# A change to a kernel

A Trainium2 kernel in raw Bass. Each change is traced through the code before it is run; then its result is given, and at the end why.

## The inputs

From the reference program:

~~~python
kernel_name = 'mk_decoder_postln_d2_seqx_r8_77da6e'
~~~

The reference program's inputs, by name, type and shape:

~~~text
x: float32 [32, 64, 512]
ctx_4096: float32 [32, 64, 512]
L0_attn_Wq: float32 [512, 512]
L0_attn_Wk: float32 [512, 128]
L0_attn_Wv: float32 [512, 128]
L0_attn_Wo: float32 [512, 512]
L0_xattn_Wq: float32 [64, 64]
L0_xattn_bq: float32 [64]
L0_xattn_Wk: float32 [64, 64]
L0_xattn_bk: float32 [64]
L0_xattn_Wv: float32 [64, 64]
L0_xattn_bv: float32 [64]
L0_xattn_Wo: float32 [64, 64]
L0_xattn_bo: float32 [64]
L0_ffn_w_gate: float32 [1376, 512]
L0_ffn_w_up: float32 [1376, 512]
L0_ffn_w_down: float32 [512, 1376]
L1_attn_Wq: float32 [4096, 512]
L1_attn_Wk_down: float32 [256, 512]
L1_attn_Wv_down: float32 [256, 512]
L1_attn_Wk_up: float32 [1024, 256]
L1_attn_Wv_up: float32 [1024, 256]
L1_attn_Wo: float32 [512, 4096]
L1_xattn_Wq: float32 [512, 64]
L1_xattn_Wk: float32 [512, 64]
L1_xattn_Wv: float32 [512, 64]
L1_xattn_Wo: float32 [64, 512]
L1_xattn_bo: float32 [64]
L1_xattn_g: float32 [1, 64, 1]
L1_ffn_gate_qweight: int32 [64, 1376]
L1_ffn_gate_scales: float16 [4, 1376]
L1_ffn_gate_zeros: int32 [4, 172]
L1_ffn_up_qweight: int32 [64, 1376]
L1_ffn_up_scales: float16 [4, 1376]
L1_ffn_up_zeros: int32 [4, 172]
L1_ffn_down_qweight: int32 [172, 512]
L1_ffn_down_scales: float16 [11, 512]
L1_ffn_down_zeros: int32 [11, 64]
~~~

## The kernel

This version passes the check below. Parts that the changes do not touch are left out, as marked.

~~~python
from contextlib import ExitStack
import numpy as np
import concourse.bass as bass
from concourse import mybir
ALU = mybir.AluOpType
ACT = mybir.ActivationFunctionType
AX = mybir.AxisListType
F32 = mybir.dt.float32
F16 = mybir.dt.float16
I32 = mybir.dt.int32
RMAX = bass.bass_isa.ReduceOp.max
P = 128
B, S, D = 32, 64, 512
ROWS = B * S
NT = ROWS // P
DC = D // P
# ... lines 17 to 19 left out
SPLIT = 64.0
SPLIT_WIDE = 8.0
def split_high(nc, out, src, factor=SPLIT):
    return nc.scalar.activation(out, src, ACT.Copy, scale=factor)
def split_low(nc, out, src, high, factor=SPLIT):
    return nc.vector.scalar_tensor_tensor(out, src, factor, high, ALU.mult, ALU.subtract)
class Scope:
# ... lines 27 to 31 left out
    def __exit__(self, *a):
        if self.sems and a[0] is None:
# ... lines 34 to 36 left out
    def sb(self, name, shape, dt=F32):
        return self.stack.enter_context(self.nc.sbuf_tensor(f"{self.name}_{name}", shape, dt))
    def ps(self, name, shape, dt=F32):
        return self.stack.enter_context(self.nc.psum_tensor(f"{self.name}_{name}", shape, dt))
    def sem(self, name):
        self.sems.append(self.nc.alloc_semaphore(f"{self.name}_{name}"))
        return self.sems[-1]
# ... lines 44 to 48 left out
class Norm:
# ... lines 50 to 77 left out
    def normed(self, dve, turn):
        dve.wait_ge(self.rstd_ready, turn)
        dve.wait_ge(self.stored, turn * 16)
        self.nc.vector.tensor_scalar(self.xn[:, :], self.y[:, :], self.mv[:, 0:1], self.rstd[:, :],
                                     ALU.subtract, ALU.mult).then_inc(self.xn_ready, 1)
# ... lines 83 to 93 left out
def attention0(nc, x_in, x_out, wq, wk, wv, wo, k):
    NH, HD, NKV = 32, 16, 8
    NQK = (NH + NKV) * HD
    with Scope(nc, "a0") as s:
# ... lines 98 to 103 left out
        NW = D + 2 * NKV * HD
        full = s.sb("full", [P, DC, NW + D])
        w_all = s.sb("w_all", [P, 2, DC, NW + D], F16)
        xt = s.sb("xt", [P, D])
        xres = s.sb("xres", [P, D])
        xT = s.sb("xT", [P, 2, DC, P], F16)
# ... lines 110 to 123 left out
        oT = s.sb("oT", [P, 2, DC, P], F16)
# ... lines 125 to 165 left out
        with s.block() as block:
            @block.sync
            def _(sp):
# ... lines 169 to 173 left out
                sp.dma_start(full[:, :, 0:n], wq.rearrange("(c p) n -> p c n", p=P)).then_inc(weights, 16)
                sp.dma_start(full[:, :, n:n + P], wk.rearrange("(c p) n -> p c n", p=P)).then_inc(weights, 16)
                sp.dma_start(full[:, :, n + P:n + 2 * P], wv.rearrange("(c p) n -> p c n", p=P)).then_inc(weights, 16)
                sp.dma_start(full[:, :, n + 2 * P:], wo.rearrange("(c p) n -> p c n", p=P)).then_inc(weights, 16)
# ... lines 178 to 306 left out
            def _(act):
                def front_x(turn):
                    act.wait_ge(xt_turned, turn)
                    split_high(nc, xT[:, 0, :, :], ps_t[:, :, :]).then_inc(x_high, 1)
# ... lines 311 to 313 left out
                def hold_values(turn, before=True):
# ... lines 315 to 317 left out
                    nc.scalar.activation(v_hold[:, :, :], ps_qkv[:, NQK:NQK + NKV * HD].rearrange("p (g d) -> p g d", d=HD),
                                         ACT.Copy, scale=SPLIT ** -2).then_inc(v_held, 1)
# ... lines 320 to 325 left out
                def exps(turn, before=True):
# ... lines 327 to 329 left out
                    nc.scalar.activation(pr[:, :, :], sc[:, :, :], ACT.Exp, scale=HD ** -0.5).then_inc(exp_ready, 1)
# ... lines 331 to 333 left out
                def keep_attended(turn):
                    act.wait_ge(o_ready, turn)
                    split_high(nc, oT[:, 0, :, :], ps_t[:, :, :]).then_inc(o_high, 1)
# ... lines 337 to 345 left out
                split_high(nc, w_all[:, 0, :, :], full[:, :, :]).then_inc(w_high, 1)
# ... lines 347 to 364 left out
            def _(dve):
                def x_low(turn):
                    dve.wait_ge(x_high, turn)
                    split_low(nc, xT[:, 1, :, :], ps_t[:, :, :], xT[:, 0, :, :]).then_inc(xT_ready, 1)
                def o_low(turn):
                    dve.wait_ge(o_high, turn)
                    split_low(nc, oT[:, 1, :, :], ps_t[:, :, :], oT[:, 0, :, :]).then_inc(oT_ready, 1)
# ... lines 372 to 401 left out
                def centre(turn):
                    dve.wait_ge(mx_ready, turn)
                    nc.vector.tensor_tensor(sc[:, :, :], sc[:, :, :], mx[:, :].unsqueeze(2).broadcast_to([P, NH, S]),
                                            ALU.subtract).then_inc(centred, 1)
# ... lines 406 to 413 left out
                def normalise(turn):
                    dve.wait_ge(xres_in, turn * 16)
                    dve.wait_ge(proj_ready, turn)
                    nc.vector.scalar_tensor_tensor(norm.y[:, :], ps_y[:, :], SPLIT ** -2, xres[:, :], ALU.mult, ALU.add
# ... lines 418 to 423 left out
                nc.vector.tensor_scalar(cos[:, :], cos[:, :], SPLIT ** -2, None, ALU.mult)
                nc.vector.tensor_scalar(sin[:, :], sin[:, :], SPLIT ** -2, None, ALU.mult).then_inc(tables, 1)
                dve.wait_ge(w_high, 1)
                split_low(nc, w_all[:, 1, :, :], full[:, :, :], w_all[:, 0, :, :]).then_inc(w_ready, 1)
# ... lines 428 to 481 left out
class Quant:
# ... lines 483 to 489 left out
        self.step = s.sem(f"{name}_step")
    def get(self, n):
        return self.par[:, n:n + 1]
    def vector(self, nc, dve):
        step, t = self.step, self.tmp
# ... lines 495 to 506 left out
        nc.vector.tensor_scalar(t[:, 2:3], t[:, 1:2], MAGIC, QMAX, ALU.subtract, ALU.min).then_inc(step, 1)
# ... lines 508 to 515 left out
def cross0(nc, x_in, ctx, x_out, w, k, xq):
# ... lines 517 to 523 left out
    with Scope(nc, "c0") as s:
# ... lines 525 to 580 left out
        with s.block() as block:
# ... lines 582 to 619 left out
            def _(pe):
# ... lines 621 to 648 left out
                def attend(turn, n, scored=None, before=True):
                    for p in range(W):
# ... lines 651 to 656 left out
                        if scored is not None:
# ... lines 658 to 684 left out
            def _(act):
# ... lines 686 to 695 left out
                def exps(turn, n):
                    act.wait_ge(centred, turn + 1)
                    act.wait_ge(wide_ready, turn * 4)
                    nc.scalar.activation(pr[:, :, :, :], dots[:, :, :, :], ACT.Exp, scale=HD ** -0.5).then_inc(exp_ready, 1)
# ... lines 700 to 721 left out
            def _(dve):
# ... lines 723 to 732 left out
                def softmax_a(turn):
# ... lines 734 to 737 left out
                    nc.vector.tensor_tensor(dots[:, :, :, :], ps_dots[:, :, :, :],
                                            mx[:, :, :].unsqueeze(2).broadcast_to([P, 4, W, BH]), ALU.subtract
# ... lines 740 to 864 left out
def ffn0(nc, x_in, x_out, w_gate, w_up, w_down, up_scratch, k, xq):
    with Scope(nc, "f0") as s:
# ... lines 867 to 869 left out
        wd = s.sb("wd", [P, 2, IT, D], F16)
        gq, uq, sq, oq = (Quant(s, s, n, NG * IT) for n in ("gate", "up", "silu", "prod"))
        with Scope(nc, "f0w") as sw:
            wgu = sw.sb("wgu", [P, 2, 2, DC, INTER], F16)
# ... lines 874 to 877 left out
def quantise_weights(nc, w_gate, w_up, w_down, k, ident, m_half, inner, wgu, wd, quants):
    BLK = 32
    with Scope(nc, "f0q") as s:
# ... lines 881 to 885 left out
        scale = s.sb("scale", [P, 2, 64])
# ... lines 887 to 891 left out
        step = s.sem("step")
# ... lines 893 to 900 left out
        with s.block() as block:
# ... lines 902 to 927 left out
            def _(dve):
                def piece(n, rows_, width, base, loaded, turn):
# ... lines 930 to 937 left out
                    nc.vector.tensor_scalar(scale[0:rows_, n, 0:nbk], big[0:rows_, 0:nbk], 1.0 / 7.0, 1e-12, ALU.mult,
                                            ALU.max).then_inc(step, 1)
                    dve.wait_ge(step, base + 2)
                    nc.vector.reciprocal(inv[0:rows_, 0:nbk], scale[0:rows_, n, 0:nbk]).then_inc(step, 1)
                    nc.vector.tensor_scalar(scale_out[0:rows_, n, 0:nbk], scale[0:rows_, n, 0:nbk], SPLIT, None, ALU.mult
# ... lines 943 to 945 left out
                def rest(n, rows_, base, turn, src, dst, flat, nbk):
# ... lines 947 to 952 left out
                    nc.vector.tensor_scalar(flat, flat, MAGIC - 8.0, MAGIC, ALU.max, ALU.subtract).then_inc(step, 1)
# ... lines 954 to 968 left out
            def _(pool):
# ... lines 970 to 975 left out
                def low(t, r0, rows_, n):
                    pool.wait_ge(high_kept, t + 1)
                    at = lambda e: wgu[:, e, :, :, bass.ds(r0, rows_)].rearrange("p m c r -> p (m c) r")
                    nc.gpsimd.tensor_tensor(at(1), whole[:, n, 0:2 * DC * P].rearrange("p (c r) -> p c r", r=P)[:, :, 0:rows_],
                                            at(0), ALU.subtract).then_inc(kept, 1)
# ... lines 981 to 983 left out
                with pool.Fori(1, GU // 2) as j:
                    for n in range(2):
                        low(2 * j + n - 2, (2 * j + n - 2) * P, P, n)
                        scaled(n, P, 2 * D, 2 * j + n + 1)
                low(GU - 3, (GU - 3) * P, P, 0)
                scaled(0, LAST, 2 * D, GU)
                low(GU - 2, (GU - 2) * P, P, 1)
                scaled(1, P, INTER, GU + 1)
                low(GU - 1, (GU - 1) * P, LAST, 0)
                for d in range(DN):
# ... lines 994 to 998 left out
                    nc.gpsimd.tensor_tensor(wd[:, 1, 0:IT - 1, cols], whole[:, t % 2, 0:(IT - 1) * P].rearrange("p (i r) -> p i r", r=P),
                                            wd[:, 0, 0:IT - 1, cols], ALU.subtract)
                    nc.gpsimd.tensor_tensor(wd[0:LAST, 1, IT - 1, cols], whole[0:LAST, t % 2, (IT - 1) * P:IT * P],
                                            wd[0:LAST, 0, IT - 1, cols], ALU.subtract).then_inc(kept, 1)
# ... lines 1003 to 1027 left out
            def _(act):
                def gate_up_piece(n, r0, rows_, turn):
                    act.wait_ge(turned, turn + 2)
                    act.wait_ge(kept, turn)
                    at = lambda b: b[:, n, 0:2 * DC * P].rearrange("p (c r) -> p c r", r=P)[:, :, 0:rows_]
                    nc.scalar.copy(at(whole), at(ps))
# ... lines 1034 to 1050 left out
def gate_up(nc, x_in, up_scratch, ident, xq, wgu, inner, gq, uq, sq):
    SIG = 65536.0
    RU, RT = 4, 3
    with Scope(nc, "f0g") as s:
# ... lines 1055 to 1057 left out
        xqT = s.sb("xqT", [P, 2, DC, ROWS], F16)
        up = s.sb("up", [P, RU, D])
        ps_t = s.ps("ps_t", [P, 2, DC, P])
        ps_w = s.ps("ps_w", [P, 4, D])
# ... lines 1062 to 1084 left out
        with s.block() as block:
# ... lines 1086 to 1101 left out
            def _(pe):
# ... lines 1103 to 1111 left out
                for m, done, kept in ((0, gate_done, gate_kept), (1, up_done, up_kept)):
                    with pe.Fori(0, NG) as g:
                        for it in range(IT):
# ... lines 1115 to 1118 left out
                            for c, a, b in products:
                                mm = pe.matmul(ps_w[0:r, bank, :], wgu[:, a, m, c, it * P:it * P + r],
# ... lines 1121 to 1124 left out
            def _(act):
                with act.Fori(0, NT // 2) as j:
                    for n in range(2):
                        turn = 2 * j + n + 1
                        act.wait_ge(x_turned, turn + 2)
                        split_high(nc, xqT[:, 0, :, bass.ds((turn - 1) * P, P)], ps_t[:, n, :, :]).then_inc(x_high, 1)
                with act.Fori(0, NG) as g:
                    for it in range(IT):
                        r = tile_rows(it)
                        act.wait_ge(gate_done, g * IT + it + 1)
                        nc.scalar.activation(inner[0:r, it, bass.ds(g * D, D)], ps_w[0:r, it % 2, :], ACT.Copy,
                                             scale=SPLIT ** -2).then_inc(gate_kept, 1)
                with act.Fori(0, NG) as g:
                    for it in range(IT):
# ... lines 1139 to 1143 left out
                        nc.scalar.activation(up[0:r, it % RU, :], ps_w[0:r, 2 + it % 2, :], ACT.Copy,
                                             scale=SPLIT ** -2).then_inc(up_kept, 1)
                        act.wait_ge(g_ready, u + 1)
                        before = max((x for x in range(IT) if x % RT == it % RT and x < it), default=None)
                        if before is None:
                            before = max(x for x in range(IT) if x % RT == it % RT) - IT
                        act.wait_ge(silu_ready, u - (it - before) + 1 + RT)
                        nc.scalar.activation(th[0:r, it % RT, :], inner[0:r, it, bass.ds(g * D, D)], ACT.Tanh,
                                             scale=0.5).then_inc(th_ready, 1)
            @block.vector
            def _(dve):
                def low(turn, n):
                    dve.wait_ge(x_high, turn)
                    at = bass.ds((turn - 1) * P, P)
                    split_low(nc, xqT[:, 1, :, at], ps_t[:, n, :, :], xqT[:, 0, :, at]).then_inc(xqT_ready, 1)
                def rounded(turn, n, j):
# ... lines 1160 to 1165 left out
                    nc.vector.tensor_scalar(xr[:, n, :], xr[:, n, :], MAGIC, xq.get(0), ALU.subtract, ALU.mult
# ... lines 1167 to 1169 left out
                with dve.Fori(0, NT // 2 - 1) as j:
                    rounded(2 * j + 2, 1, j)
                    low(2 * j + 1, 0)
                    rounded(2 * j + 3, 0, j + 1)
                    low(2 * j + 2, 1)
                rounded(NT, 1, NT // 2 - 1)
                low(NT - 1, 0)
                low(NT, 1)
# ... lines 1178 to 1188 left out
                with dve.Fori(0, NG) as g:
# ... lines 1190 to 1192 left out
                    def first(it):
# ... lines 1194 to 1200 left out
                        nc.vector.tensor_scalar(part, part, MAGIC, gq.get(0)[0:r], ALU.subtract, ALU.mult).then_inc(g_ready, 1)
# ... lines 1202 to 1215 left out
                    for it in range(IT):
                        first(it)
# ... lines 1218 to 1250 left out
def product(nc, up_scratch, inner, uq, sq, oq):
# ... lines 1252 to 1254 left out
    with Scope(nc, "f0p") as s:
        up = s.sb("up", [P, BUFS, ROWS])
        both = s.sb("both", [P, 1])
# ... lines 1258 to 1272 left out
        with s.block() as block:
# ... lines 1274 to 1288 left out
            def _(act):
                def round_gate(it, r):
                    nc.scalar.activation(gate(it, r), gate(it, r), ACT.Identity, bias=magic[0:r, 0:1], scale=sq.get(1)[0:r]
                                         ).then_inc(g_rounded, 1)
                def round_up(n, it, r, loads):
                    wait_apart(act, up_in[n], loads * 16, held)
                    nc.scalar.activation(up[0:r, n, :], up[0:r, n, :], ACT.Identity, bias=magic[0:r, 0:1],
                                         scale=uq.get(1)[0:r]).then_inc(u_rounded, 1)
                def scale_gate(it, r):
# ... lines 1298 to 1300 left out
                    nc.scalar.activation(gate(it, r), gate(it, r), ACT.Copy, scale=both[0:r, :]).then_inc(g_ready, 1)
# ... lines 1302 to 1322 left out
            def _(dve):
# ... lines 1324 to 1331 left out
                def multiply(n, it, r):
                    dve.wait_ge(g_ready, it + 1)
                    dve.wait_ge(u_clipped, it + 1)
                    nc.vector.scalar_tensor_tensor(gate(it, r), up[0:r, n, :], MAGIC, gate(it, r), ALU.subtract, ALU.mult
# ... lines 1336 to 1364 left out
def down0(nc, x_in, x_out, inner, wd, oq, m_half):
    with Scope(nc, "f0d") as s:
        xres = s.sb("xres", [P, D])
        o = s.sb("o", [P, 2, IT, P])
        op = s.sb("op", [P, 2, 2, IT, P], F16)
        scale = s.sb("scale", [P, 1])
# ... lines 1371 to 1379 left out
        with s.block() as block:
# ... lines 1381 to 1403 left out
            def _(dve):
                def round_(turn, n):
# ... lines 1406 to 1411 left out
                    nc.vector.tensor_scalar(o[:, n, :, :], o[:, n, :, :], MAGIC, scale[:, :], ALU.subtract, ALU.mult
                                            ).then_inc(o_rounded, 1)
                def finish(turn, n):
                    dve.wait_ge(xres_in, turn * 16)
                    dve.wait_ge(y_done, turn + 2)
                    nc.vector.scalar_tensor_tensor(norm.y[:, :], ps_y[:, n, :], 1.0 / (SPLIT * SPLIT_WIDE), xres[:, :],
                                                   ALU.mult, ALU.add).then_inc(norm.y_ready, 1)
                    norm.vector(dve, turn)
                nc.vector.tensor_scalar(scale[:, :], oq.get(0), SPLIT_WIDE, None, ALU.mult).then_inc(scale_ready, 1)
# ... lines 1421 to 1444 left out
            def _(pool):
                def low(turn, n):
                    pool.wait_ge(o_high, turn)
                    nc.gpsimd.tensor_tensor(op[:, n, 1, :, :], o[:, n, :, :], op[:, n, 0, :, :], ALU.subtract).then_inc(o_ready, 1)
                low(1, 0)
                low(2, 1)
                with pool.Fori(0, NT // 2 - 1) as j:
                    norm.root(pool, 2 * j + 1, m_half)
                    low(2 * j + 3, 0)
                    norm.root(pool, 2 * j + 2, m_half)
                    low(2 * j + 4, 1)
                norm.root(pool, NT - 1, m_half)
                norm.root(pool, NT, m_half)
NH1, NKV1, HD1, LAT = 32, 8, 128, 32
STEP = 256
NS = ROWS // STEP
def latent1(nc, x_in, x_out, w, lat_scratch, k):
    with Scope(nc, "a1") as s:
        ident = s.sb("ident", [P, P])
        wq = s.sb("wq", [P, 2, DC, NH1 * HD1], F16)
        wo = s.sb("wo", [P, 2, NH1, D], F16)
        wku = s.sb("wku", [P, 2, NKV1 * HD1])
        wvu = s.sb("wvu", [P, 2, NKV1 * HD1])
        latents(nc, x_in, w, lat_scratch, k, ident, (wq, wo, wku, wvu))
        attend1(nc, x_in, x_out, lat_scratch, k, ident, (wq, wo, wku, wvu))
def latents(nc, x_in, w, lat_scratch, k, ident, weights):
    PIECE = 2048
    with Scope(nc, "l1") as s:
# ... lines 1473 to 1510 left out
        with s.block() as block:
# ... lines 1512 to 1558 left out
            def _(act):
                def split(m):
                    act.wait_ge(piece_in[m % 2], 16 * (m // 2 + 1))
                    split_high(nc, pieces[m][1][0], stage[:, m % 2, :]).then_inc(high_ready, 1)
# ... lines 1563 to 1578 left out
                    ins.then_inc(moved_act, 1)
                    for m in range(per_group * g + 2, per_group * (g + 1)):
                        split(m)
            @block.vector
            def _(dve):
                def split(m):
                    dve.wait_ge(high_ready, m + 1)
                    split_low(nc, pieces[m][1][1], stage[:, m % 2, :], pieces[m][1][0]).then_inc(low_ready, 1)
                for g in range(NG):
                    split(per_group * g)
                    split(per_group * g + 1)
                    if g >= 2:
                        dve.wait_ge(stored[g % 2], 16 * (g // 2))
                    for t in (1, 3):
                        dve.wait_ge(c_done, 4 * g + t + 1)
                        ins = move(nc.vector.tensor_copy, t, g % 2)
                    ins.then_inc(moved_dve, 1)
                    for m in range(per_group * g + 2, per_group * (g + 1)):
                        split(m)
                dve.wait_ge(low_ready, len(pieces))
def attend1(nc, x_in, x_out, lat_scratch, k, ident, weights):
    G, R = NKV1, NH1 // NKV1
    BB = STEP // S
    USES = 2 + 4 + 3 * G
    with Scope(nc, "m1") as s:
        causal = s.sb("causal", [P, S])
        m_half = s.sb("m_half", [P, 1])
        xt = s.sb("xt", [P, 2, D])
        xres = s.sb("xres", [P, 2, D])
        xT = s.sb("xT", [P, 2, DC, STEP], F16)
# ... lines 1609 to 1616 stand in the diff
        ident16 = s.sb("ident16", [P, P], F16)
        mx = s.sb("mx", [P, 2 * BB])
        sm = s.sb("sm", [P, 2 * BB])
        rs = s.sb("rs", [P, 2 * BB])
        pT = s.sb("pT", [P, 2, 2, 2, P], F16)
        aT = s.sb("aT", [P, 2, R, BB, S], F16)
        norm = Norm(nc, s, ahead=2)
        ps_w = s.ps("ps_w", [P, 2, D])
        ps_s = s.ps("ps_s", [P, 2, BB, S])
        ps_p = s.ps("ps_p", [P, 2, 2, 2, P], F16)
        ps_o = s.ps("ps_o", [P, 2, BB // 2, R * S])
        ps_y = s.ps("ps_y", [P, 2, D])
        consts = s.sem("consts")
        xt_in = s.sem("xt_in")
        xres_in = s.sem("xres_in")
        lat_in = s.sem("lat_in")
        w_done = s.sem("w_done")
        w_kept = s.sem("w_kept")
        scores_ready = s.sem("scores_ready")
        masked = s.sem("masked")
        mx_ready = s.sem("mx_ready")
        centred = s.sem("centred")
        exp_ready = s.sem("exp_ready")
        sum_ready = s.sem("sum_ready")
        inv_ready = s.sem("inv_ready")
        ident16_ready = s.sem("ident16_ready")
# ... lines 1643 to 1651 stand in the diff
        x_high = s.sem("x_high")
        a_high = s.sem("a_high")
        aT_ready = s.sem("aT_ready")
        used = s.sem("used")
        wq, wo, wku, wvu = weights
        def first_use(g):
            return 2 if g == 0 else 9 + 3 * (g - 1)
        with s.block() as block:
            @block.sync
            def _(sp):
                sp.dma_start(causal[:, :], k["causal"]).then_inc(consts, 16)
                sp.dma_start(m_half[:, :], k["m_half"]).then_inc(consts, 16)
                def pair(dram, i):
                    return dram[bass.ds(i * STEP, STEP), :].rearrange("(t p) n -> p t n", p=P)
                sp.dma_start(xt[:, :, :], pair(x_in, 0)).then_inc(xt_in, 16)
                sp.dma_start(lat[:, :, :], lat_scratch[:, :, 0:STEP]).then_inc(lat_in, 16)
                sp.dma_start(xres[:, :, :], pair(x_in, 0)).then_inc(xres_in, 16)
                def stores(i):
                    for t in range(2):
                        norm.store(sp, x_out, 2 * i + t, 2 * i + t + 1)
                def load_xt(i):
                    sp.wait_ge(w_done, (i - 1) * USES + 2)
                    sp.dma_start(xt[:, :, :], pair(x_in, i)).then_inc(xt_in, 16)
                def load_lat(i):
                    sp.wait_ge(w_done, i * USES)
                    sp.dma_start(lat[:, :, :], lat_scratch[:, :, bass.ds(i * STEP, STEP)]).then_inc(lat_in, 16)
                load_xt(1)
                with sp.Fori(0, NS - 2) as i:
                    load_lat(i + 1)
                    load_xt(i + 2)
                    stores(i)
                    sp.dma_start(xres[:, :, :], pair(x_in, i + 1)).then_inc(xres_in, 16)
                load_lat(NS - 1)
                stores(NS - 2)
                sp.dma_start(xres[:, :, :], pair(x_in, NS - 1)).then_inc(xres_in, 16)
                stores(NS - 1)
                sp.wait_ge(norm.stored, 16 * (NT + 1))
            @block.tensor
            def _(pe):
                def bank(i, n):
                    pe.wait_ge(w_kept, i * USES + n + 1)
                    return ps_w[:, n % 2, :]
# ... lines 1694 to 1708 left out
                def queries(i, g, rp):
                    if g == 0 and rp == 0:
                        pe.wait_ge(w_kept, i * USES + 4)
                    b = bank(i, first_use(g) + rp)
                    for r in range(2):
                        h = R * g + 2 * rp + r
                        products = [(c, *parts) for c in range(DC) for parts in PARTS]
                        for c, m, n in products:
                            mm = pe.matmul(b[:, r * STEP:(r + 1) * STEP], wq[:, m, c, h * HD1:(h + 1) * HD1],
                                           xT[:, n, c, :], start=(c, m, n) == products[0], stop=(c, m, n) == products[-1])
                    mm.then_inc(w_done, 1)
                def keys(i, g):
                    if g == 0:
                        pe.wait_ge(lat_in, 16 * i + 16)
                    b = bank(i, first_use(g) + 2)
                    for f in range(2):
                        mm = pe.matmul(b[:, 0:STEP], wku[:, f, g * HD1:(g + 1) * HD1], lat[:, f, :],
                                       start=f == 0, stop=f == 1)
                    mm.then_inc(w_done, 1)
                def scores(i, g):
                    pe.wait_ge(w_kept, i * USES + first_use(g) + 3 + 2)
                    for bb in range(BB):
                        for rp in range(2):
                            mm = pe.matmul(ps_s[:, rp, bb, :],
                                           qT[:, g % 2, bb, 2 * rp:2 * rp + 2, :].rearrange("p r q -> p (r q)"),
                                           kT[:, g % 2, bb * S:(bb + 1) * S], start=True, stop=True)
                    mm.then_inc(scores_ready, 1)
                def turn_probs(unit):
                    pe.wait_ge(probs_split, unit)
                    for e in range(2):
                        for t in range(2):
                            for rp in range(2):
                                mm = pe.transpose(ps_p[:, e, t, rp, :], pr_parts[:, e, BB * rp + 2 * t:BB * rp + 2 * t + 2, :]
                                                  .rearrange("p b k -> p (b k)"), ident16[:, :])
# ... lines 1743 to 1754 stand in the diff
                def output(i, g, unit):
                    pe.wait_ge(aT_ready, 2 * unit)
                    if g == 0:
                        pe.wait_ge(norm.y_ready, 2 * i + 2)
                    for t in range(2):
                        products = [(r, *parts) for r in range(R) for parts in PARTS]
                        for r, m, n in products:
                            mm = pe.matmul(ps_y[:, t, :], aT[:, m, r, 2 * t:2 * t + 2, :].rearrange("p b q -> p (b q)"),
                                           wo[:, n, R * g + r, :], start=g == 0 and (r, m, n) == products[0],
                                           stop=g == G - 1 and (r, m, n) == products[-1])
                    mm.then_inc(used, 1)
                def step(i, more=True):
                    for g in range(G):
                        unit = i * G + g + 1
                        if g < G - 1:
                            queries(i, g + 1, 0)
                        elif more:
                            turn_x(i + 1)
                        if g > 0:
                            output(i, g - 1, unit - 1)
                        turn_probs(unit)
                        if g < G - 1:
                            queries(i, g + 1, 1)
                            keys(i, g + 1)
                        elif more:
                            queries(i + 1, 0, 0)
                            queries(i + 1, 0, 1)
                            keys(i + 1, 0)
                        attend(i, g, unit)
                        if g < G - 1:
                            scores(i, g + 1)
                        elif more:
                            scores(i + 1, 0)
                            values(i + 1)
                    output(i, G - 1, unit)
                pe.wait_ge(ident16_ready, 1)
                turn_x(0)
                queries(0, 0, 0)
                queries(0, 0, 1)
                keys(0, 0)
                scores(0, 0)
                values(0)
                with pe.Fori(0, NS - 1) as i:
                    step(i)
                step(NS - 1, more=False)
            @block.scalar
            def _(act):
                def keep(i, n, dst, src, scale=1.0):
                    act.wait_ge(w_done, i * USES + n + 1)
                    nc.scalar.activation(dst, src(ps_w[:, n % 2, :]), ACT.Copy, scale=scale).then_inc(w_kept, 1)
                def keep_x(i):
                    for t in range(2):
                        act.wait_ge(w_done, i * USES + t + 1)
                        split_high(nc, xT[:, 0, :, t * P:(t + 1) * P], ps_w[:, t, :].rearrange("p (c r) -> p c r", c=DC)
                                   ).then_inc(x_high, 1)
# ... lines 1810 to 1819 stand in the diff
                def keep_keys(i, g):
                    keep(i, first_use(g) + 2, kT[:, g % 2, :], lambda b: b[:, 0:STEP])
                def exps(unit):
                    act.wait_ge(centred, unit)
                    nc.scalar.activation(pr[:, :, :], sc[:, :, :], ACT.Exp, scale=HD1 ** -0.5).then_inc(exp_ready, 1)
                def step(i, more=True):
                    for g in range(G):
# ... lines 1827 to 1832 stand in the diff
                            keep_x(i + 1)
                        act.wait_ge(probs_ready, unit)
                        nc.scalar.copy(pr_parts[:, 0, :, :], pr[:, :, :]).then_inc(probs_high, 1)
                        act.wait_ge(turned, unit)
                        nc.scalar.copy(pT[:, :, :, :, :].rearrange("p e t r q -> p (e t r q)"),
                                       ps_p[:, :, :, :, :].rearrange("p e t r q -> p (e t r q)")).then_inc(pT_ready, 1)
                        if g < G - 1:
                            keep_queries(i, g + 1, 1)
                            keep_keys(i, g + 1)
                        elif more:
                            keep_queries(i + 1, 0, 0)
                            keep_queries(i + 1, 0, 1)
                            keep_keys(i + 1, 0)
                        act.wait_ge(o_done, unit)
                        act.wait_ge(used, unit)
                        for e in range(2):
                            split_high(nc, aT[:, 0, :, e::2, :].rearrange("p r t q -> p t r q"),
                                       ps_o[:, e, :, :].rearrange("p t (r q) -> p t r q", r=R), 1 / SPLIT).then_inc(a_high, 1)
                    if more:
                        keep_values(i + 1, 0)
                        exps(unit + 1)
                        keep_values(i + 1, 1)
                act.sem_inc(w_kept, 2)
                keep_x(0)
                keep_queries(0, 0, 0)
                keep_queries(0, 0, 1)
                keep_keys(0, 0)
                keep_values(0, 0)
                exps(1)
                keep_values(0, 1)
                with act.Fori(0, NS - 1) as i:
                    step(i)
                step(NS - 1, more=False)
            @block.vector
            def _(dve):
                nc.vector.tensor_copy(ident16[:, :], ident[:, :]).then_inc(ident16_ready, 1)
                dve.sem_inc(norm.stored, 16)
                dve.sem_inc(norm.y_ready, 2)
# ... lines 1871 to 1877 stand in the diff
                    dve.wait_ge(masked, unit)
                    nc.vector.tensor_reduce(mx[:, :], sc[:, :, :], AX.X, ALU.max).then_inc(mx_ready, 1)
# ... lines 1880 to 1885 stand in the diff
                    nc.vector.reciprocal(rs[:, :], sm[:, :]).then_inc(inv_ready, 1)
# ... lines 1887 to 1892 stand in the diff
                        split_low(nc, xT[:, 1, :, t * P:(t + 1) * P], ps_w[:, t, :].rearrange("p (c r) -> p c r", c=DC),
                                  xT[:, 0, :, t * P:(t + 1) * P]).then_inc(w_kept, 1)
                def attended_low(unit):
                    for e in range(2):
                        dve.wait_ge(a_high, 2 * unit - 1 + e)
                        for t in range(BB // 2):
                            ins = split_low(nc, aT[:, 1, :, 2 * t + e, :], ps_o[:, e, t, :].rearrange("p (r q) -> p r q", r=R),
                                            aT[:, 0, :, 2 * t + e, :], 1 / SPLIT)
                        ins.then_inc(aT_ready, 1)
                def finish(i):
                    dve.wait_ge(xres_in, 16 * i + 16)
                    dve.wait_ge(used, i * G + G + 1)
                    for t in range(2):
                        nc.vector.scalar_tensor_tensor(norm.y[:, :], ps_y[:, t, :], SPLIT ** -2, xres[:, t, :], ALU.mult, ALU.add
# ... lines 1907 to 1919 stand in the diff
                    softmax((NS - 1) * G + g + 1)
                attended_low(NS * G)
                finish(NS - 1)
                norm.end(dve)
            @block.gpsimd
            def _(pool):
                def probs_low(unit):
# ... lines 1927 to 1956 stand in the diff
    NP2 = 4
    NB = D // P
    with Scope(nc, "c1") as s:
        ident = s.sb("ident", [P, P])
        m_half = s.sb("m_half", [P, 1])
        seqs = s.sb("seqs", [P, 2])
        w2 = s.sb("w2", [P, 2, D])
        wv = s.sb("wv", [P, NP2, S])
        wo = s.sb("wo", [P, NP2, S])
        wvo = s.sb("wvo", [S, 8, S])
        bo_g = s.sb("bo_g", [P, 2])
        xt = s.sb("xt", [P, D])
        ct = s.sb("ct", [P, D])
        ctT = s.sb("ctT", [P, NB, P])
        xres = s.sb("xres", [P, D])
        qd = s.sb("qd", [P, NB, D])
        qs = s.sb("qs", [P, 2, NB, D])
        qmx = s.sb("qmx", [P, NB, 8])
        qsm = s.sb("qsm", [P, NB, 8])
        qrs = s.sb("qrs", [P, NB, 8])
        kmx = s.sb("kmx", [P, NP2])
        ksm = s.sb("ksm", [P, NP2])
        krs = s.sb("krs", [P, NP2])
        ek = s.sb("ek", [P, NP2, D])
        ekT = s.sb("ekT", [P, NB, D])
        sums = s.sb("sums", [S, D])
        m = s.sb("m", [P, NP2, S])
        qT = s.sb("qT", [P, NP2, D])
        fo = s.sb("fo", [P, D])
# ... lines 1986 to 1992 left out
        ps_w = s.ps("ps_w", [P, 4, D])
# ... lines 1994 to 2035 left out
        with s.block() as block:
# ... lines 2037 to 2065 left out
            def _(pe):
                def queries(seq, b, n):
                    at = slice(64 * b, 64 * b + 64)
                    pe.wait_ge(ek_ready, 4 * seq + n + 1)
                    pe.matmul(ps_w[:, n, :], xt[at, n * P:(n + 1) * P], w2[at, 0, :], start=True, stop=True
                              ).then_inc(q_done, 1)
                def keys(seq, b, n):
                    at = slice(64 * b, 64 * b + 64)
                    pe.wait_ge(q_centred, 4 * seq + n + 1)
                    pe.matmul(ps_w[:, n, :], w2[at, 1, n * P:(n + 1) * P], ct[at, :], start=True, stop=True
# ... lines 2076 to 2148 left out
                for h in range(8):
                    at = slice(S * (h % 2), S * (h % 2) + S)
                    mm = pe.matmul((ps_a, ps_f)[h % 2][0:S, h // 2 * S:h // 2 * S + S], wv[at, h // 2, :], wo[at, h // 2, :],
# ... lines 2152 to 2177 left out
            def _(act):
# ... lines 2179 to 2181 left out
                def exp_keys(seq, n):
                    act.wait_ge(kmx_ready, 4 * seq + n + 1)
                    nc.scalar.activation(ek[:, n, :], ps_w[:, n, :], ACT.Exp, bias=kmx[:, n:n + 1],
# ... lines 2185 to 2237 left out
            def _(dve):
                def centre_queries(seq, n):
                    dve.wait_ge(q_done, 4 * seq + n + 1)
                    src = ps_w[:, n, :].rearrange("p (h d) -> p h d", h=8)
                    nc.vector.tensor_reduce(qmx[:, n, :], src, AX.X, ALU.max).then_inc(qmx_ready, 1)
                    dve.wait_ge(qmx_ready, 4 * seq + n + 1)
                    nc.vector.tensor_tensor(qd[:, n, :].rearrange("p (h d) -> p h d", h=8), src,
                                            qmx[:, n, :].unsqueeze(2).broadcast_to([P, 8, S]), ALU.subtract
                                            ).then_inc(q_centred, 1)
                def key_max(seq, n):
                    dve.wait_ge(k_done, 4 * seq + n + 1)
                    nc.vector.tensor_reduce(kmx[:, n:n + 1], ps_w[:, n, :], AX.X, ALU.max, negate=True).then_inc(kmx_ready, 1)
# ... lines 2250 to 2346 left out
def ffn1(nc, x_in, out, w, k):
    with Scope(nc, "f1") as s:
        ident = s.sb("ident", [P, P])
        m_half = s.sb("m_half", [P, 1])
        wg = s.sb("wg", [P, 2, DC, INTER], F16)
        wu = s.sb("wu", [P, 2, DC, INTER], F16)
        wd = s.sb("wd", [P, 2, IT, D], F16)
        unpack(nc, w, k, ident, m_half, (wg, wu, wd))
        swiglu(nc, x_in, out, ident, m_half, wg, wu, wd)
def unpack(nc, w, k, ident, m_half, weights):
    with Scope(nc, "f1u") as s:
# ... lines 2358 to 2361 left out
        scale = s.sb("scale", [P, 2, IT * D], F16)
        full = s.sb("full", [P, 2, IT * D])
# ... lines 2364 to 2373 left out
        with s.block() as block:
            @block.sync
            def _(sp):
# ... lines 2377 to 2379 left out
                for i, (name, kt, n) in enumerate(mats):
# ... lines 2381 to 2391 left out
                    sp.dma_start(scale[:, b, 0:kt * n], ss).then_inc(w_in[b], 16)
# ... lines 2393 to 2400 left out
            def _(dve):
                dve.wait_ge(consts, 48)
                count = [0, 0]
                for i, (name, kt, n) in enumerate(mats):
# ... lines 2405 to 2408 left out
                    for r, lo, hi in parts:
                        qp = q[0:r, b, lo:hi]
                        last = nc.vector.tensor_scalar(qp, qp, nibble[0:r, :], 15, ALU.logical_shift_right, ALU.bitwise_and)
                    last.then_inc(q_ready, 1)
                    zv = z[:, 0:kt * n].rearrange("p (m j) -> p m j", j=8)
                    for j in range(8):
                        last = nc.vector.tensor_scalar(zv[:, :, j], zeros[:, b, 0:kt * n // 8], 4 * j, 15,
                                                       ALU.logical_shift_right, ALU.bitwise_and)
                    last.then_inc(z_ready, 1)
# ... lines 2418 to 2421 left out
                    for r, lo, hi in parts:
                        out = full[0:r, b, lo:hi]
                        last = nc.vector.scalar_tensor_tensor(out, q[0:r, b, lo:hi], 1.0, z[0:r, lo:hi], ALU.subtract,
                                                              ALU.subtract)
                    last.then_inc(diff, 1)
                    dve.wait_ge(diff, i + 1)
                    for r, lo, hi in parts:
                        out = full[0:r, b, lo:hi]
                        last = nc.vector.scalar_tensor_tensor(out, out, SPLIT, scale[0:r, b, lo:hi], ALU.mult, ALU.mult)
                    last.then_inc(done, 1)
                dve.wait_ge(high_ready, 3)
                for i, r, lo, hi in list(pieces())[2:]:
                    ins = nc.vector.tensor_tensor(part(i, 1, r, lo, hi), full[0:r, i % 2, lo:hi], part(i, 0, r, lo, hi),
                                                  ALU.subtract)
# ... lines 2436 to 2438 left out
            def _(act):
                for i, r, lo, hi in pieces():
                    act.wait_ge(done, i + 1)
                    ins = nc.scalar.copy(part(i, 0, r, lo, hi), full[0:r, i % 2, lo:hi])
# ... lines 2443 to 2445 left out
            def _(pool):
                for i, r, lo, hi in list(pieces())[:2]:
                    pool.wait_ge(high_ready, i + 1)
                    nc.gpsimd.tensor_tensor(part(i, 1, r, lo, hi), full[0:r, i % 2, lo:hi], part(i, 0, r, lo, hi),
                                            ALU.subtract).then_inc(low_ready, 1)
def swiglu(nc, x_in, out, ident, m_half, wg, wu, wd):
    with Scope(nc, "f1m") as s:
        xt = s.sb("xt", [P, 4, D])
        xres = s.sb("xres", [P, 4, D])
        xT = s.sb("xT", [P, 2, DC, D], F16)
# ... lines 2456 to 2458 left out
        h = s.sb("h", [P, 2, IT, D], F16)
        y16 = s.sb("y16", [P, 2, D], F16)
# ... lines 2461 to 2479 left out
        with s.block() as block:
# ... lines 2481 to 2530 left out
            def _(act):
                act.sem_inc(y_kept, 2)
                with act.Fori(0, NG) as g:
                    for t in range(4):
                        act.wait_ge(x_turned, 4 * g + t + 1)
                        split_high(nc, xT[:, 0, :, t * P:(t + 1) * P], ps_t[:, t % 2, :, :]).then_inc(x_high, 1)
                    def h_part(it):
# ... lines 2538 to 2541 left out
                        split_high(nc, h[0:r, 0, it, :], hf[0:r, it % 2, :], SPLIT_WIDE).then_inc(h_high, 1)
                    for it in range(IT):
                        r = tile_rows(it)
                        act.wait_ge(g_done, g * IT + it + 1)
                        nc.scalar.activation(th[0:r, it % 2, :], ps_g[0:r, it % 2, :], ACT.Tanh, scale=0.5 / SPLIT ** 2
# ... lines 2547 to 2550 left out
                    for t in range(4):
                        act.wait_ge(y_done, 4 * g + t + 2)
                        act.wait_ge(norm.y_ready, 4 * g + t + 1)
                        nc.scalar.activation(y16[:, t % 2, :], ps_y[:, t % 2, :], ACT.Copy, scale=1.0 / (SPLIT * SPLIT_WIDE)
                                             ).then_inc(y_kept, 1)
            @block.vector
            def _(dve):
# ... lines 2558 to 2563 left out
                with dve.Fori(0, NG) as g:
                    for t in range(4):
                        dve.wait_ge(x_high, 4 * g + t + 1)
                        split_low(nc, xT[:, 1, :, t * P:(t + 1) * P], ps_t[:, t % 2, :, :], xT[:, 0, :, t * P:(t + 1) * P]
                                  ).then_inc(xT_ready, 1)
                    def h_part(it):
                        r = tile_rows(it)
                        dve.wait_ge(h_high, g * IT + it + 1)
                        split_low(nc, h[0:r, 1, it, :], hf[0:r, it % 2, :], h[0:r, 0, it, :], SPLIT_WIDE).then_inc(h_ready, 1)
                    for it in range(IT):
# ... lines 2574 to 2580 left out
                        nc.vector.scalar_tensor_tensor(hf[0:r, it % 2, :], t1[0:r, it % 2, :], 0.5 / SPLIT ** 4,
# ... lines 2582 to 2617 left out
def constants():
# ... lines 2619 to 2623 left out
    return {
# ... lines 2625 to 2629 left out
        "m_half": np.full((P, 1), -0.5, np.float32),
        "m_half8": np.full((P, 8), -0.5, np.float32),
# ... lines 2632 to 2665 left out
    both = lambda a: np.concatenate([a, a], 0)
# ... lines 2667 to 2679 left out
~~~

## The check

Each version is built for the chip and then run in the instruction-level simulator with its race detector on. The run must end, and the outputs must be finite and agree with the reference within bounds. A version can fail by a data race, a semaphore race, a deadlock, NaN or inf, wrong values, a read of memory that it has not written, or a refusal by the build. The simulator fills memory that was never written with NaN and refuses most reads of bytes that still belong to an earlier tile.

## Change 1, to the kernel above

~~~diff
--- before.py
+++ after.py
@@ -1609,8 +1609,7 @@
         lat = s.sb("lat", [P, 4, STEP])
         qT = s.sb("qT", [P, 2, BB, R, S])
         kT = s.sb("kT", [P, 2, STEP])
-        v = s.sb("v", [P, 2, G * HD1])
-        v_parts = s.sb("v_parts", [P, 2, 2, G * HD1], F16)
+        v = s.sb("v", [P, 2, 2, G * HD1], F16)
         sc = s.sb("sc", [P, 2 * BB, S])
         pr = s.sb("pr", [P, 2 * BB, S])
         pr_parts = s.sb("pr_parts", [P, 2, 2 * BB, S], F16)
@@ -1643,9 +1642,7 @@
         probs_ready = s.sem("probs_ready")
         probs_high = s.sem("probs_high")
         probs_split = s.sem("probs_split")
-        v_kept = s.sem("v_kept")
         v_high = s.sem("v_high")
-        v_split = s.sem("v_split")
         turned = s.sem("turned")
         pT_ready = s.sem("pT_ready")
         o_done = s.sem("o_done")
@@ -1743,12 +1740,12 @@
                     mm.then_inc(turned, 1)
                 def attend(i, g, unit):
                     if g == 0:
-                        pe.wait_ge(v_split, 4 * i + 4)
+                        pe.wait_ge(w_kept, i * USES + 9 + 2)
                     pe.wait_ge(pT_ready, unit)
                     for bb in range(BB):
                         at = slice(64 * (bb % 2), 64 * (bb % 2) + 64)
                         for m, n in PARTS:
-                            mm = pe.matmul(ps_o[:, bb % 2, bb // 2, :], v_parts[at, m, bb // 2, g * HD1:(g + 1) * HD1],
+                            mm = pe.matmul(ps_o[:, bb % 2, bb // 2, :], v[at, m, bb // 2, g * HD1:(g + 1) * HD1],
                                            pT[at, n, bb // 2, :, :].rearrange("p r q -> p (r q)"),
                                            start=(m, n) == PARTS[0], stop=(m, n) == PARTS[-1])
                     mm.then_inc(o_done, 1)
@@ -1810,10 +1807,7 @@
                 def keep_values(i, t):
                     for h in range(2):
                         act.wait_ge(w_done, i * USES + 5 + 2 * t + h + 1)
-                        nc.scalar.activation(v[:, t, h * D:(h + 1) * D], ps_w[:, (5 + 2 * t + h) % 2, :], ACT.Copy, scale=SPLIT
-                                             ).then_inc(v_kept, 1)
-                        act.wait_ge(v_kept, 4 * i + 2 * t + h + 1)
-                        act.sem_inc(w_kept, 1)
+                        split_high(nc, v[:, 0, t, h * D:(h + 1) * D], ps_w[:, (5 + 2 * t + h) % 2, :]).then_inc(v_high, 1)
                 def keep_queries(i, g, rp):
                     keep(i, first_use(g) + rp, qT[:, g % 2, :, 2 * rp:2 * rp + 2, :].rearrange("p b r q -> p r b q"),
                          lambda b: b.rearrange("p (r b q) -> p r b q", r=2, q=S), scale=SPLIT ** -2)
@@ -1827,6 +1821,8 @@
                         unit = i * G + g + 1
                         if g > 0:
                             exps(unit)
+                        if g == 0:
+                            act.wait_ge(w_kept, i * USES + 9 + 2)
                         if g < G - 1:
                             keep_queries(i, g + 1, 0)
                         elif more:
@@ -1871,7 +1867,12 @@
                 dve.sem_inc(used, 1)
                 dve.wait_ge(consts, 32)
                 n = 2 * BB
-                def softmax(unit):
+                def values_low(i, t):
+                    for h in range(2):
+                        dve.wait_ge(v_high, 4 * i + 2 * t + h + 1)
+                        split_low(nc, v[:, 1, t, h * D:(h + 1) * D], ps_w[:, (5 + 2 * t + h) % 2, :],
+                                  v[:, 0, t, h * D:(h + 1) * D]).then_inc(w_kept, 1)
+                def softmax(unit, i=None):
                     dve.wait_ge(scores_ready, unit)
                     nc.vector.tensor_tensor(sc[:, :, :], ps_s[:, :, :, :].rearrange("p r b k -> p (r b) k"),
                                             causal[:, :].unsqueeze(1).broadcast_to([P, n, S]), ALU.add).then_inc(masked, 1)
@@ -1880,6 +1881,8 @@
                     dve.wait_ge(mx_ready, unit)
                     nc.vector.tensor_tensor(sc[:, :, :], sc[:, :, :], mx[:, :].unsqueeze(2).broadcast_to([P, n, S]),
                                             ALU.subtract).then_inc(centred, 1)
+                    if i is not None:
+                        values_low(i, 0)
                     dve.wait_ge(exp_ready, unit)
                     nc.vector.tensor_reduce(sm[:, :], pr[:, :, :], AX.X, ALU.add).then_inc(sum_ready, 1)
                     dve.wait_ge(sum_ready, unit)
@@ -1887,6 +1890,8 @@
                     dve.wait_ge(inv_ready, unit)
                     nc.vector.scalar_tensor_tensor(pr[:, :, :], pr[:, :, :], SPLIT, rs[:, :].unsqueeze(2).broadcast_to([P, n, S]),
                                                    ALU.mult, ALU.mult).then_inc(probs_ready, 1)
+                    if i is not None:
+                        values_low(i, 1)
                 def x_low(i):
                     for t in range(2):
                         dve.wait_ge(x_high, 2 * i + t + 1)
@@ -1907,13 +1912,13 @@
                                                        ).then_inc(norm.y_ready, 1)
                         norm.vector(dve, 2 * i + t + 1)
                 x_low(0)
-                softmax(1)
+                softmax(1, 0)
                 with dve.Fori(0, NS - 1) as i:
                     for g in range(G):
                         if g == G - 1:
                             x_low(i + 1)
                         attended_low(i * G + g + 1)
-                        softmax(i * G + g + 2)
+                        softmax(i * G + g + 2, i + 1 if g == G - 1 else None)
                     finish(i)
                 for g in range(1, G):
                     attended_low((NS - 1) * G + g)
@@ -1927,30 +1932,18 @@
                     pool.wait_ge(probs_high, unit)
                     nc.gpsimd.tensor_tensor(pr_parts[:, 1, :, :], pr[:, :, :], pr_parts[:, 0, :, :], ALU.subtract
                                             ).then_inc(probs_split, 1)
-                def split_values(i):
-                    for n in range(4):
-                        t, h = n // 2, n % 2
-                        full = v[:, t, h * D:(h + 1) * D]
-                        high, low = (v_parts[:, e, t, h * D:(h + 1) * D] for e in range(2))
-                        pool.wait_ge(v_kept, 4 * i + n + 1)
-                        nc.gpsimd.tensor_copy(high, full).then_inc(v_high, 1)
-                        pool.wait_ge(v_high, 4 * i + n + 1)
-                        nc.gpsimd.tensor_tensor(low, full, high, ALU.subtract).then_inc(v_split, 1)
-                def step(i, first=False, last=False):
+                def step(i, first=False):
                     probs_low(i * G + 1)
                     if not first:
                         for t in range(2):
                             norm.root(pool, 2 * i + t - 1, m_half)
                     for g in range(1, G):
                         probs_low(i * G + g + 1)
-                    if not last:
-                        split_values(i + 1)
                 pool.wait_ge(consts, 32)
-                split_values(0)
                 step(0, first=True)
                 with pool.Fori(1, NS - 1) as i:
                     step(i)
-                step(NS - 1, last=True)
+                step(NS - 1)
                 for t in range(2):
                     norm.root(pool, 2 * NS + t - 1, m_half)
 def cross1(nc, x_in, ctx, x_out, w, k):
~~~

### Trace

1. The hunks in order.
- Buffers: `v` becomes F16 `[P, 2, 2, G * HD1]`, indexed part, t, column; `v_parts` goes.
- Semaphores: `v_kept` and `v_split` go; `v_high` stays.
- PE `attend`: the wait at g=0 becomes `w_kept` at `i * USES + 9 + 2`, and the stationary operand is `v[at, m, bb // 2, ...]`.
- ACT `keep_values`: writes `v[:, 0, t, ...]` straight from `ps_w`, increments `v_high`, and no longer increments `w_kept`.
- ACT `step`: a `w_kept` wait is added at g=0.
- DVE: `values_low` is new, called from `softmax` in two places when `i` is given.
- DVE calls: `softmax(1, 0)`, and `i + 1` is passed at g = G-1.
- Pool: `split_values` and the `last` flag go.

2. Numbering of uses. USES = 2+4+24 = 30. Uses 0,1 are the x turns, 2,3 are queries of g=0, 4 is keys, 5..8 are values, 9,10,11 are g=1, and so on. ACT starts with `act.sem_inc(w_kept, 2)`, so keeping uses 0..n gives n+3. Use 8 kept gives 11 at i=0 and 41 at i=1. This matches `i * USES + 9 + 2`. `keep_values` waits `w_done` for 6,7,8,9, which are uses 5..8. The body of `values` on PE is left out; the diff does not alter it.

3. Can the moved `w_kept` increments meet a wait out of turn? ACT increments for use 4 through `keep_keys(i, 0)`. DVE increments for use 5 only after `dve.wait_ge(v_high, 4 * i + 2 * t + h + 1)`, and that `v_high` comes from an ACT instruction behind `keep_keys`. The Trainium skill, on PSUM, gives ScalarE's queue as strict FIFO. Uses 5,6,7,8 are then incremented by DVE alone, in order.
Use 9 is the danger. `queries(i, 1, 0)` may start at `w_kept` 10, that is with use 7 kept and use 8 not. Its keep on ACT could then raise the count to 11 in place of use 8's. The added `act.wait_ge(w_kept, i * USES + 9 + 2)` stands before `keep_queries(i, g + 1, 0)`, so ACT's increment for use 9 comes after all four from DVE. At i=1 the same line asks for 41 before use 39's increment. The question closes at that wait.

4. Do the other waits on `w_kept` still mean what they did? `scores(i, 0)` asks i*30+7, uses 0..4; values come later on PE, so no value increment can stand in. The bank rule for use 7 asks 8, which only use 5's DVE increment supplies. Use 8 asks 9, from use 6. Use 10 asks 11, from use 8. At the step boundary, use 0 of step i+1 depends on keeps by ACT from g=7, and `x_low(i + 1)` waits `x_high`, which follows those keeps on ACT. All consistent.

5. PSUM banks. Use 5 is in bank 1, use 6 in bank 0, use 7 in bank 1, use 8 in bank 0. ACT reads bank 1 for use 5, then `v_high` lets DVE read the same bank; ACT meanwhile reads bank 0 for use 6. Could ACT come back to bank 1 while DVE reads it? ACT needs `w_done` of use 7, and PE writes use 7 only at `w_kept` 8, after DVE has left bank 1. For use 8 DVE reads bank 0 while PE writes use 9 into bank 1, and ACT reads bank 1 only after 11. Use 10 into bank 0 waits 11. No two engines share a bank at once here.

6. Deadlock, first trip. ACT runs `keep_values(0, 0)`, `exps(1)`, `keep_values(0, 1)`. DVE runs scores, max, `centred`, `values_low(0, 0)`, `exp_ready`, sum, `probs_ready`, `values_low(0, 1)`. PE has `scores` then `values`. Uses 5 and 6 can be produced at once; ACT raises `v_high` to 2. DVE reaches `centred` without needing ACT's later work, lowers 5 and 6, and `w_kept` reaches 9. PE writes uses 7 and 8. ACT's `exps(1)` needs only `centred`. DVE passes `probs_ready` and lowers 7 and 8, giving 11. ACT's wait at g=0 then passes before it needs `probs_ready`. No cycle.

7. Deadlock, middle and last trips. At g=7 of step i, DVE runs `x_low(i + 1)`, `attended_low(8i+8)`, `softmax(8i+9, i + 1)`, then `finish(i)`. `attended_low` needs `a_high`, which ACT raises before `keep_values(i + 1, 0)`. PE's order is attend, `scores(i + 1, 0)`, `values(i + 1)`, then `output(i, 7)`; values wait on DVE, which waits only on scores and ACT. `finish(i)` comes after, so its `used` wait cannot block the lows. With NS = 8, trip i=6 supplies step 7's values; the tail softmaxes pass no `i`, and ACT's tail has `more=False`. Counts match: `v_high` ends at 32, with four waited per step.

8. Who protects `v` from being overwritten? PE reads `v` through attend(i, 7). ACT waits `o_done` at 8i+8 before `keep_values(i + 1, 0)`, and DVE writes part 1 only after the `v_high` that follows. For the first read, PE's wait at 11 carries DVE's four increments, and behind them ACT's `v_high`. Both halves are written on all 128 partitions, columns 0..511 and 512..1023 for t=0,1, before that read. `v_parts` is referenced in no printed line after the change.

9. Values and legality. The old high was F16 of 64·ps, the low 64·ps minus high. `split_high` and `split_low` with factor 64 give the same two parts, so the scale through `attended_low` is unaltered. `split_low` has one PSUM input and one SBUF input, which agrees with the Trainium skill's rule of at most one PSUM tensor for VectorE; its output is SBUF. Space shrinks.

10. Removed Pool work. `pr_parts[:, 1]` and `pr` are ordered by `probs_high`, `probs_split`, `turned`, none of which `split_values` raised. Pool's `norm.root` calls keep indices 2i-1, 2i. In `softmax`, `values_low` touches neither `pr`, `sm` nor `sc`, and every existing wait stays.

11. Forecast: nothing found fails. The riskiest access is the shared `w_kept` count at use 8 against use 9, closed by ACT's added wait at `i * USES + 9 + 2`. The remaining doubt lies in the unprinted `values` body and in how strictly the detector treats increments from two engines. A pass is expected.

Verdict before the run: it passes the check (chance of passing: 89 in 100).

### Result

The version passed the check.

## Why change 1 passed

A near version failed with a data race:

~~~text
PsumBankConflict: PSUM bank conflict (core 0): PE WRITE(m1_ps_w) and the earlier DVE READ(m1_ps_w) both use PSUM bank 0, partitions 0-31, and nothing orders them: the earlier instruction is DVE instruction #2418 and engine PE is only synchronized with DVE instructions through #2417.
[cut]
~~~

From that version to this one:

~~~diff
--- before.py
+++ after.py
@@ -1822,4 +1822,6 @@
                         if g > 0:
                             exps(unit)
+                        if g == 0:
+                            act.wait_ge(w_kept, i * USES + 9 + 2)
                         if g < G - 1:
                             keep_queries(i, g + 1, 0)
~~~

The weak point is `w_kept`, a plain count that ACT and DVE both raise; DVE already raised it in `x_low` before the change. Value uses 5 to 8 are counted by DVE in `values_low`; query and key uses are counted by ACT in `keep`. From the initial 2, uses 0..7 kept give 10, and that lets PE write use 9 while DVE may still be reading use 8 in bank 0 of `ps_w`.

In the near version ACT could then keep use 9 and raise the count to 11. PE's `pe.wait_ge(w_kept, i * USES + n + 1)` for use 10 asks for 11, so ACT's increment met it in place of DVE's for use 8, and PE wrote use 10 into bank 0. The message names that kind of pair: PE WRITE and an earlier DVE READ of `m1_ps_w`, bank 0, with PE synchronised only through #2417, one before #2418. That #2418 is use 8's `split_low` is likely; the message does not say.

The lines that differ are `if g == 0:` and `act.wait_ge(w_kept, i * USES + 9 + 2)`. ACT now waits for 11 before `keep_queries(i, g + 1, 0)`, so all four DVE increments precede use 9's. The same wait keeps `attend`'s threshold of 11 honest. The rule comes from the code's counts and the message: a threshold orders a read only if no other increment can stand in.

On a chip. No chip run of this version is shown, and a pass in the simulator leaves that open.

The trace in hindsight. The forecast was right, and by the right cause. Step 3 decided it: with use 8 not yet kept the count is 10, use 9's keep could make 11, and the added ACT wait shuts that out. Step 5 carried it to the banks, use 10 into bank 0 at 11, which is the kind of pair the near version's message names. Steps 2 and 11 left the body of `values` open because it is not printed. The pass settles, for the simulator, the doubt about increments from two engines.

To carry over. When a change moves some increments of a shared count to another engine, find the first later increment by the old engine and check that it cannot be issued before the moved ones have arrived, since a threshold does not tell whose increment met it.
